# A change to a kernel

A Trainium2 kernel in Tile for eight cores. Each change is traced through the code before it is run; then its result is given, and at the end why.

## The inputs

From the reference program:

~~~python
kernel_name = 'mk_seq_preln_d1_jaxref_r4_06a885'
_drawn_inputs = setup_float32
def setup_float32(seed: int=0):
    np.random.seed(seed)
    _w = jnp.asarray
    def _L0_attn_setup():
        import jax, jax.numpy as jnp
        import numpy as np
        D_MODEL = 256
        H = 4
        DK = 128
        DV = 64
        EPS = 1e-05
        SCALE = DK ** (-0.5)
        def _delta_rule(q, k, v, beta):
            b = q.shape[0]
            qt = jnp.moveaxis(q, 1, 0)
            kt = jnp.moveaxis(k, 1, 0)
            vt = jnp.moveaxis(v, 1, 0)
            bt = jnp.moveaxis(beta, 1, 0)
            S0 = jnp.zeros((b, H, DK, DV), q.dtype)
            def step(S, inp):
                q_t, k_t, v_t, b_t = inp
                pred = jnp.einsum('bhk,bhkv->bhv', k_t, S)
                delta = (v_t - pred) * b_t[..., None]
                S = S + k_t[..., :, None] * delta[..., None, :]
                o_t = jnp.einsum('bhk,bhkv->bhv', q_t, S)
                return (S, o_t)
            _, o = jax.lax.scan(step, S0, (qt, kt, vt, bt))
            return jnp.moveaxis(o, 0, 1)
        key = jax.random.key(0)
        ks = jax.random.split(key, 8)
        w = lambda k, i, o: jax.random.normal(k, (i, o), jnp.float32) * 2.0 ** (-2.5) * (6.0 / (i + o)) ** 0.5 * 2
        return {'x': jax.random.normal(ks[0], (2, 1024, D_MODEL), jnp.float32), 'Wq': w(ks[1], D_MODEL, H * DK), 'Wk': w(ks[2], D_MODEL, H * DK), 'Wv': w(ks[3], D_MODEL, H * DV), 'Wb': w(ks[4], D_MODEL, H), 'Wg': w(ks[5], D_MODEL, H * DV), 'Wo': w(ks[6], H * DV, D_MODEL), 'norm_w': jnp.ones((DV,), jnp.float32)}
    _L0_attn_in = _L0_attn_setup()
    def _L0_ffn_setup():
        import jax, jax.numpy as jnp
        import numpy as np
        B, S, D, E, K = (4, 512, 256, 8, 2)
        H = 4 * D
        key = jax.random.key(0)
        k0, k1, k2, k3 = jax.random.split(key, 4)
        x = jax.random.normal(k0, (B, S, D), dtype=jnp.float32)
        router_w = jax.random.normal(k1, (E, D), dtype=jnp.float32) * 0.02
        w1 = jax.random.normal(k2, (E, H, D), dtype=jnp.float32) * 0.02
        w2 = jax.random.normal(k3, (E, D, H), dtype=jnp.float32) * 0.02
        return {'x': x, 'router_w': router_w, 'w1': w1, 'w2': w2}
    _L0_ffn_in = _L0_ffn_setup()
    _d = {'L0_attn_x': _L0_attn_in['x'], 'L0_attn_Wq': _L0_attn_in['Wq'], 'L0_attn_Wk': _L0_attn_in['Wk'], 'L0_attn_Wv': _L0_attn_in['Wv'], 'L0_attn_Wb': _L0_attn_in['Wb'], 'L0_attn_Wg': _L0_attn_in['Wg'], 'L0_attn_Wo': _L0_attn_in['Wo'], 'L0_attn_norm_w': _L0_attn_in['norm_w'], 'L0_ffn_router_w': _L0_ffn_in['router_w'], 'L0_ffn_w1': _L0_ffn_in['w1'], 'L0_ffn_w2': _L0_ffn_in['w2']}
    _x0 = _d['L0_attn_x']
    _d['L0_attn_x'] = jax.random.normal(jax.random.fold_in(jax.random.key(0), 1), (8, 512, 256), dtype=_x0.dtype)
    del _x0
    return _d
def setup_float32(seed=0):
    import zlib
    import numpy as np
    out = dict(_drawn_inputs(seed))
    spreads = {'L0_attn_norm_w': (1.0, 0.2)}
    factors = {}
    for name, (base, spread) in spreads.items():
        noise = np.random.default_rng([zlib.crc32(name.encode()), seed]).standard_normal(out[name].shape)
        drawn = base * np.exp(spread * noise) if base else spread * noise
        out[name] = jnp.asarray(drawn.astype(out[name].dtype))
    for name, factor in factors.items():
        out[name] = (out[name] * factor).astype(out[name].dtype)
    return out
def setup_inputs():
    return {k: jnp.asarray(v).astype(jnp.bfloat16) for k, v in setup_float32(0).items()}
~~~

## The kernel

This version passes the check below. Parts that the changes do not touch are left out, as marked.

~~~python
import numpy as np
import concourse.bass as bass
import concourse.tile as tile
from concourse import mybir
from concourse.kernels.custom_comms.operand import DstId, remote_transfer
from concourse.libnrt import PhysicalAddress, get_dma_mask_from_physical, logical_to_physical_core_id
BF = mybir.dt.bfloat16
F32 = mybir.dt.float32
F16 = mybir.dt.float16
U16 = mybir.dt.uint16
U32 = mybir.dt.uint32
I32 = mybir.dt.int32
ACT = mybir.ActivationFunctionType
OP = mybir.AluOpType
AX = mybir.AxisListType
H, DK, DV, E, CAP = 4, 128, 64, 8, 160
NCH = 4
NS = E * CAP // 128
NXI = 4
NARM = 256
NEX = 2
S0 = NEX * CAP // 128
def input_shard_spec():
    return {"L0_attn_x": (("core_a", "core_b", "hbm"), None, None)}
class Sched:
    def __init__(self, banks):
        self.free = {}
        self.done = {}
        self.banks = [(0.0, b) for b in banks]
        self.ready = []
        self.parked = {}
        self.seq = 0
        self.now = 0.0
    def add(self, gen, prio=0.0, t=0.0):
        self.ready.append([t, prio, self.seq, gen, None, 0])
        self.seq += 1
    def sig(self, key, extra=0.0):
        self.done[key] = self.now + extra
    def give(self, bank):
        self.banks.append((self.now, bank))
        self.cur[5] = 0
# ... lines 42 to 121 left out
def kernel(tc, ins, outs):
# ... lines 123 to 127 left out
    with tc.manual_schedule(), tc.tile_pool(name="cst", bufs=1) as cst, tc.tile_pool(name="big", bufs=1) as big, \
            tc.tile_pool(name="wk", bufs=4) as wk, tc.tile_pool(name="dr", bufs=1, space=bass.MemoryType.DRAM) as dr, \
            tc.tile_pool(name="ps", bufs=1, space=bass.MemoryType.PSUM) as ps:
        xt = big.tile([128, NCH, 256], BF, name="xt")
        xr = x[0].rearrange("(c p) d -> p c d", p=128)
        ca = cst.tile([128, can.shape[1]], U16, name="ca")
        c16 = cst.tile([128, cbn.shape[1]], U16, name="c16")
        wkt = big.tile([128, 2, 512], BF, name="wkt")
        wqt = big.tile([128, 2, 512], BF, name="wqt")
        wvg = big.tile([128, 2, 512], BF, name="wvg")
        wbt = big.tile([128, 2, 4], BF, name="wbt")
        wot = big.tile([128, 2, 256], BF, name="wot")
        rwt = big.tile([8, 256], BF, name="rwt")
        nwt = big.tile([128, 1], BF, name="nwt")
# ... lines 142 to 144 left out
        nc.scalar.dma_start(xt[:, 1:4], xr[:, 1:4])
        nc.sync.dma_start(ca[:], cad[:, :])
        nc.scalar.add_instruction(mybir.InstLoadActFuncSet(
            name=nc.get_next_instruction_name(), engine=mybir.EngineType.Activation, ins=[], outs=[], act_func_set_id=6))
        nc.sync.dma_start(wkt[:], kp(ins["L0_attn_Wk"]))
        nc.sync.dma_start(wbt[:], kp(ins["L0_attn_Wb"]))
        nc.sync.dma_start(c16[:], cbd[:, :])
        nc.sync.dma_start(wqt[:], kp(ins["L0_attn_Wq"]))
        nc.sync.dma_start(wvg[:, :, 0:256], kp(ins["L0_attn_Wv"]))
        nc.sync.dma_start(wvg[:, :, 256:512], kp(ins["L0_attn_Wg"]))
        nc.sync.dma_start(wot[:], kp(ins["L0_attn_Wo"]))
        nc.sync.dma_start(rwt[:], ins["L0_ffn_router_w"][:, :])
        nc.sync.dma_start(nwt[0:64], nw2)
        nc.sync.dma_start(nwt[64:128], nw2)
        w1T = [big.tile([128, 2, 1024], BF, name=f"w1T{e}") for e in range(E)]
        w2T = [big.tile([128, 8, 256], BF, name=f"w2T{e}") for e in range(E)]
        for e in range(E):
            nc.sync.dma_start_transpose(w1T[e][:], ins["L0_ffn_w1"][e])
            nc.sync.dma_start_transpose(w2T[e][:], ins["L0_ffn_w2"][e])
        ident = ca[:, 0:128].bitcast(BF)
        cf = ca[:, 128:].bitcast(F32)
        iota8, iotah, tokc, capn, eps5, eps12 = cf[:, 0:8], cf[:, 0:NS], cf[:, 16:20], cf[:, 20:28], cf[:, 28:29], cf[:, 29:30]
        cb = c16[:].bitcast(BF)
        causal, triu, ones = (cb[:, i * 128:(i + 1) * 128] for i in range(3))
        maskc = {s: c16[:, 384 + 64 * i:448 + 64 * i] for i, s in enumerate((1, 2, 4, 8, 16, 32, 64))}
        mask1t = c16[:, 832:896]
        capb = cb[:, 896:904]
        iotat = c16[:, 904:1416].bitcast(F16)
        iota16 = iotat[:, 0:128]
        x1 = big.tile([128, NCH, 256], F32, name="x1")
        xd = dr.tile([512, 256], BF, name="xd")
        tki = big.tile([128, NS], U32, name="tki")
        sw = big.tile([128, 2, NS], F32, name="sw")
        mine = big.tile([128, NCH, 256], BF, name="mine")
        x2T = big.tile([128, 2, 512], BF, name="x2T")
        oh = big.tile([128, NCH, 2, 8], BF, name="oh")
        fl = big.tile([128, NCH, 8], F32, name="fl")
        e8 = big.tile([128, NCH, 8], F32, name="e8")
        Z = big.tile([128, NCH], F32, name="Z")
        xhi = big.tile([128, NCH, 256], BF, name="xhi")
        xlo = big.tile([128, NCH, 256], BF, name="xlo")
        x2n = [big.tile([128, 256], BF, name=f"x2n{c}") for c in range(NCH)]
        Ag = big.tile([128, NCH, NEX, CAP], BF, name="Ag")
        yT = big.tile([128, 2, NS * 128], BF, name="yT")
        every = dr.tile([NCH, 128, 8, 256], BF, name="every")
        xgT = big.tile([128, 2, NS * 128], BF, name="xgT")
        wv = big.tile([128, NCH, 2], F32, name="wv")
        cnt = big.tile([128, 1], I32, name="cnt")
        xg = [big.tile([128, 256], BF, name=f"xg{s}") for s in range(NS)]
        sc = Sched([f"P{i}" for i in range(8)])
        BANK = ("bank",)
        W = lambda *k: ("wait", k)
        ANY = lambda a, v: ("any", {"ACT": a, "DVE": v})
        def pst(b, shape, name, dt=F32):
            return ps.tile(shape, dt, tag=b, bufs=1, name=name)
        def wt(shape, dt, name):
            return wk.tile(shape, dt, tag=name, bufs=4, name=name)
        def copy(e, dst, src):
            (nc.scalar.copy if e == "ACT" else nc.vector.tensor_copy)(dst, src)
        def ln(src, dst, tag):
            st, mv, l = wt([128, 6], F32, tag + "st"), wt([128, 2], F32, tag + "mv"), wt([128, 1], F32, tag + "l")
            yield "DVE", .34
            nc.vector.bn_stats(st[:], src)
            yield "DVE", .07
            nc.vector.bn_aggr(mv[:], st[:])
            yield "ACT", .14
            nc.scalar.activation(l[:], mv[:, 1:2], ACT.Ln, bias=eps5)
            yield "ACT", .14
            nc.scalar.activation(l[:], l[:], ACT.Exp, scale=-0.5)
            yield "DVE", .3
            nc.vector.tensor_scalar(dst, src, mv[:, 0:1], l[:], OP.subtract, OP.mult)
        at_cm = tc.tile_pool(name="at", bufs=1)
        at = at_cm.__enter__()
        xnT = at.tile([128, 2, 512], BF, name="xnT")
        qT = at.tile([128, H, 512], BF, name="qT")
        kn = at.tile([128, NCH, 512], BF, name="kn")
        vt = at.tile([128, NCH, 256], BF, name="vt")
        gate = at.tile([128, NCH, 256], BF, name="gate")
        per = lambda n, k=NCH: [at.tile([128, H, 128], BF, name=f"{n}{c}") for c in range(k)]
        kT, Pm, Nt, WT, Dm, DT = (per(n) for n in ("kT", "Pm", "Nt", "WT", "D", "DT"))
        LV = (2, 4, 8, 16, 32, 64)
        XI = {s: at.tile([128, NXI, H, 128], BF, tag=f"L{i}", name=f"XI{s}") for i, s in enumerate(LV)}
        rwT = at.tile([128, 2, 8], BF, name="rwT")
        l1 = at.tile([128, NCH, H], F32, name="l1")
        sv = at.tile([128, NCH, H], F32, name="sv")
        sk = at.tile([128, NCH, H], F32, name="sk")
        ss = at.tile([128, NCH, H], F32, name="ss")
        oss = at.tile([128, NCH, H], F32, name="oss")
# ... lines 233 to 250 left out
        def g_ln(c):
            yield W(f"x{c}")
            xn = wt([128, 256], BF, "xn")
            yield from ln(xt[:, c], xn[:], "a")
            b = yield "PEB", .21
            pt = pst(b, [128, 2, 128], "pt", BF)
            for k in range(2):
                nc.tensor.transpose(pt[:, k], xn[:, k * 128:k * 128 + 128], ident)
            yield "DVE", .2
            nc.vector.tensor_copy(xnT[:, :, c * 128:c * 128 + 128], pt[:])
            sc.give(b)
            sc.sig(("xnT", c))
        def g_beta():
            yield W("wb", *[("xnT", c) for c in range(NCH)])
            b = yield "PEB", .2
            psB = pst(b, [128, NCH, H], "psB")
            for c in range(NCH):
                for k in range(2):
                    nc.tensor.matmul(psB[:, c], xnT[:, k, c * 128:c * 128 + 128], wbt[:, k], start=k == 0, stop=k == 1)
            yield "DVE", .08
            nc.vector.tensor_scalar(l1[:], psB[:], -1.0, 44.0, OP.mult, OP.min)
            sc.give(b)
            yield "ACT", .14
            nc.scalar.activation(l1[:], l1[:], ACT.Exp)
# ... lines 275 to 280 left out
        def halves(ap, s, odd):
            return ap.rearrange("p h (b two s) -> p h b two s", two=2, s=s)[:, :, :, odd, :]
        def halves2(ap, s, odd):
            return ap.rearrange("p (b two s) -> p b two s", two=2, s=s)[:, :, odd, :]
        def mk(m, s):
            return m.rearrange("p (b s) -> p b s", s=s).unsqueeze(1).to_broadcast([128, H, 64 // s, s])
        def cmp_(ap, s):
            return ap.rearrange("p h (b s) -> p h b s", s=s)
        def g_k(c):
            cs = slice(c * 128, c * 128 + 128)
            yield W("wk", ("xnT", c))
            b = yield "PEB", .85
            pk = pst(b, [128, H, 128], "pk")
            for k in range(2):
                nc.tensor.matmul(pk[:].rearrange("p h d -> p (h d)"), xnT[:, k, cs], wkt[:, k], start=k == 0, stop=k == 1)
            sq = wt([128, 128], BF, "sq")
            yield "ACT", .5
            for h in range(H):
                nc.scalar.activation(sq[:], pk[:, h], ACT.Square, accum_out=ss[:, c, h:h + 1])
            yield "ACT", .14
            nc.scalar.activation(sk[:, c], ss[:, c], ACT.Ln, bias=eps12)
            yield W("l1")
            yield "DVE", .07
            nc.vector.tensor_add(sk[:, c], sk[:, c], l1[:, c])
            yield "ACT", .14
            nc.scalar.activation(sk[:, c], sk[:, c], ACT.Exp, scale=-0.5)
            e = yield ANY(1.0, .6)
            if e == "ACT":
                for h in range(H):
                    nc.scalar.mul(kn[:, c, h * 128:h * 128 + 128], pk[:, h], sk[:, c, h:h + 1])
            else:
                nc.vector.tensor_tensor(kn[:, c].rearrange("p (h d) -> p h d", h=H), pk[:],
                                        sk[:, c].unsqueeze(2).to_broadcast([128, H, 128]), OP.mult)
            sc.give(b)
            b = yield "PEB", .43
            pt = pst(b, [128, H, 128], "pkt", BF)
            for h in range(H):
                nc.tensor.transpose(pt[:, h], kn[:, c, h * 128:h * 128 + 128], ident)
            yield "DVE", .33
            nc.vector.tensor_copy(kT[c][:], pt[:])
            sc.give(b)
            sc.sig(("kT", c))
            b = yield "PEB", .43
            pg = pst(b, [128, H, 128], "pg")
            for h in range(H):
# ... lines 326 to 334 left out
            for s in LV:
# ... lines 336 to 351 left out
                if s != 64:
                    e = yield "any", {"ACT": .26, "DVE": .33}
                    copy(e, halves(Dm[c][:], s, 0), cmp_(pd[:, 0], s))
                    t0 = sc.now
                e = yield ANY(.26, .33)
                copy(e, halves(DT[c][:], s, 1), cmp_(pd[:, 1], s))
                sc.give(b)
            sc.sig(("T", c))
            if c:
                b = yield "PEB", .43
                pw = pst(b, [128, H, 128], "pw")
                for h in range(H):
                    nc.tensor.matmul(pw[:, h], kn[:, c, h * 128:h * 128 + 128], DT[c][:, h])
                yield "ACT", .48
                nc.scalar.mul(WT[c][:], pw[:], -1.0)
                sc.give(b)
                sc.sig(("WT", c))
        def g_v(c):
            cs = slice(c * 128, c * 128 + 128)
            yield W("wv", "sv", ("xnT", c))
            b = yield "PEB", .85
            pv = pst(b, [128, 512], "pv")
            for k in range(2):
                nc.tensor.matmul(pv[:], xnT[:, k, cs], wvg[:, k], start=k == 0, stop=k == 1)
            yield "DVE", .34
            nc.vector.tensor_tensor(vt[:, c].rearrange("p (h d) -> p h d", h=H), pv[:, 0:256].rearrange("p (h d) -> p h d", h=H),
                                    sv[:, c].unsqueeze(2).to_broadcast([128, H, 64]), OP.mult)
            sc.sig(("vt", c))
            eg = wt([128, 256], F32, "eg")
            yield "ACT", .26
            nc.scalar.activation(eg[:], pv[:, 256:512], ACT.Exp, scale=-1.0)
            yield "POOL", .81
            nc.gpsimd.tensor_scalar(eg[:], eg[:], 1e19, None, OP.min)
            yield "ACT", .31
            nc.scalar.activation(eg[:], eg[:], ACT.Ln, bias=1.0)
            sg = wt([128, 256], BF, "sg")
            yield "ACT", .31
            nc.scalar.activation(sg[:], eg[:], ACT.Exp, scale=-1.0)
            yield "DVE", .34
            nc.vector.tensor_tensor(gate[:, c], pv[:, 256:512], sg[:], OP.mult)
            sc.give(b)
            sc.sig(("gate", c))
        def g_q(h):
            yield W("wq", *[("xnT", c) for c in range(NCH)])
            b = yield "PEB", .85
            pq = pst(b, [128, 512], "pq")
            for k in range(2):
                nc.tensor.matmul(pq[:], wqt[:, k, h * 128:h * 128 + 128], xnT[:, k], start=k == 0, stop=k == 1)
            e = yield ANY(.48, .6)
            if e == "ACT":
                nc.scalar.mul(qT[:, h], pq[:], DK ** -0.5)
            else:
                nc.vector.tensor_scalar(qT[:, h], pq[:], DK ** -0.5, None, OP.mult)
            sc.give(b)
            sc.sig(("q", h))
        def g_p(c):
            cs = slice(c * 128, c * 128 + 128)
            yield W(("kT", c), *[("q", h) for h in range(H)])
            b = yield "PEB", .43
            pp = pst(b, [128, H, 128], "pp")
            for h in range(H):
                nc.tensor.matmul(pp[:, h], kT[c][:, h], qT[:, h, cs])
            yield "DVE", .6
            nc.vector.tensor_tensor(Pm[c][:], pp[:], causal.unsqueeze(1).to_broadcast([128, H, 128]), OP.mult)
            sc.give(b)
            sc.sig(("P", c))
        def g_rw():
            yield W("rw")
            b = yield "PEB", .1
            pr = pst(b, [128, 2, 8], "prw", BF)
            for k in range(2):
                nc.tensor.transpose(pr[:, k], rwt[:, k * 128:k * 128 + 128], ident[0:8, 0:8])
            yield "DVE", .07
            nc.vector.tensor_copy(rwT[:], pr[:])
            sc.give(b)
            sc.sig("rwT")
        st = {}
        def g_chain():
            Sb = None
            acc = None
            for c in range(NCH):
                cs = slice(c * 128, c * 128 + 128)
                yield W(("T", c), ("vt", c))
                if c == 0:
                    bs = st["bs"] = yield BANK
                b = yield BANK
                st["po", c] = b, pst(b, [128, 2, H, 64], "ch")
                ch = st["po", c][1]
                yield "PE", .21
                for h in range(H):
                    nc.tensor.matmul(ch[:, 0, h], DT[c][:, h], vt[:, c, h * 64:h * 64 + 64], start=h == 0, stop=c == 0, skip_group_check=True)
                if c:
                    yield W(("WT", c), "Sb")
                    yield "PE", .21
                    for h in range(H):
                        nc.tensor.matmul(ch[:, 0, h], WT[c][:, h], Sb[:, h], start=False, stop=True, skip_group_check=True)
                dl = wt([128, H, 64], BF, "dl")
                yield "ACT", .26
                nc.scalar.copy(dl[:], ch[:, 0])
                if acc is None:
                    acc = st["S"] = pst(bs, [128, 512], "pS")
                    pS = acc[:, 0:256].rearrange("p (h d) -> p h d", h=H)
                Sp = Sb
                if c < NCH - 1:
                    yield "PE", .21
                    for h in range(H):
                        nc.tensor.matmul(pS[:, h], kn[:, c, h * 128:h * 128 + 128], dl[:, h], start=c == 0 and h == 0, stop=c == NCH - 2,
                                         skip_group_check=True)
                    Sb = wt([128, H, 64], BF, "Sb")
                    yield "DVE", .33
                    nc.vector.tensor_copy(Sb[:], pS)
                    sc.sig("Sb")
                yield W(("P", c))
                yield "PE", .42
                if c:
                    for h in range(H):
                        nc.tensor.matmul(ch[:, 1, h], qT[:, h, cs], Sp[:, h], start=False, stop=False, skip_group_check=True)
                for h in range(H):
                    nc.tensor.matmul(ch[:, 1, h], Pm[c][:, h], dl[:, h], start=False, stop=True, skip_group_check=True)
                sc.sig(("po", c))
        def g_post(c):
            cs = slice(c * 128, c * 128 + 128)
            yield W(("po", c), ("gate", c), "wo", "rwT")
            b, ch = st["po", c]
            po = ch[:, 1]
            osq = wt([128, 64], BF, "osq")
            yield "ACT", .44
            for h in range(H):
                nc.scalar.activation(osq[:], po[:, h], ACT.Square, accum_out=oss[:, c, h:h + 1])
            yield "ACT", .14
            nc.scalar.activation(oss[:, c], oss[:, c], ACT.Ln, scale=1.0 / DV, bias=eps5)
            yield "ACT", .14
            nc.scalar.activation(oss[:, c], oss[:, c], ACT.Exp, scale=-0.5)
            og = wt([128, H * 64], BF, "og")
            yield "DVE", .52
            for h in range(H):
                hs = slice(h * 64, h * 64 + 64)
                nc.vector.scalar_tensor_tensor(og[:, hs], po[:, h], oss[:, c, h:h + 1], gate[:, c, hs], OP.mult, OP.mult)
            sc.give(b)
            b = yield "PEB", .21
            pt = pst(b, [128, 2, 128], "pot", BF)
            for k in range(2):
                nc.tensor.transpose(pt[:, k], og[:, k * 128:k * 128 + 128], ident)
            ogT = wt([128, 2, 128], BF, "ogT")
            e = yield ANY(.26, .2)
            copy(e, ogT[:], pt[:])
            sc.give(b)
            b = yield "PEB", .43
            pa = pst(b, [128, 256], "pa")
            for k in range(2):
                nc.tensor.matmul(pa[:], ogT[:, k], wot[:, k], start=k == 0, stop=k == 1)
            yield "DVE", .34
            nc.vector.tensor_add(x1[:, c], xt[:, c], pa[:])
            sc.give(b)
            sc.sig(("x1", c))
            xn = x2n[c]
            yield from ln(x1[:, c], xn[:], "f")
            nc.sync.dma_start(xd[cs, :], xn[:])
            b = yield "PEB", .21
            pt = pst(b, [128, 2, 128], "pxt", BF)
            for k in range(2):
                nc.tensor.transpose(pt[:, k], xn[:, k * 128:k * 128 + 128], ident)
            e = yield ANY(.26, .2)
            copy(e, x2T[:, :, cs], pt[:])
            sc.give(b)
            b = yield "PEB", .05
            pl = pst(b, [128, 8], "pl")
            for k in range(2):
                nc.tensor.matmul(pl[:, 0:8], x2T[:, k, cs], rwT[:, k], start=k == 0, stop=k == 1)
            mx, ix = wt([128, 8], F32, "mx"), wt([128, 8], U16, "ix")
            yield "DVE", .08
            nc.vector.max(mx[:], pl[:, 0:8])
            yield "DVE", .08
            nc.vector.max_index(ix[:], mx[:], pl[:, 0:8])
            sc.give(b)
            yield "DVE", .09, 0.0
            nc.vector.tensor_tensor(oh[:, c], ix[:, 0:2].unsqueeze(2).to_broadcast([128, 2, 8]),
                                    iota8.unsqueeze(1).to_broadcast([128, 2, 8]), OP.is_equal)
            sc.sig(("oh", c), .2)
            nm = wt([128, 1], F32, "nm")
            yield "DVE", .07
            nc.vector.tensor_scalar(nm[:], mx[:, 0:1], -1.0, None, OP.mult)
            yield "ACT", .3
            nc.scalar.activation(e8[:, c], mx[:], ACT.Exp, bias=nm[:], accum_out=Z[:, c:c + 1])
            sc.sig(("e8", c))
        def g_hilo(c):
            yield W(("x1", c))
            yield "POOL", .7
            nc.gpsimd.tensor_copy(xhi[:, c], x1[:, c])
            yield "POOL", .9
            nc.gpsimd.tensor_tensor(xlo[:, c], x1[:, c], xhi[:, c], OP.subtract)
            sc.sig(("hilo", c))
        def g_route(c0, c1):
            n = c1 - c0
            last = c1 == NCH
            cr = slice(c0, c1)
            yield W(*[("oh", c) for c in range(c1)])
            b = yield "PEB", .06 * n + .1
            pR = pst(b, [128, n + 1, 8], "pR")
            for c in range(c0, c1):
                m = 2 * (c + 1)
                for i in range(m):
                    nc.tensor.matmul(pR[:, c - c0], ones if i < 2 * c else triu, oh[:, i // 2, i % 2], start=i == 0, stop=False)
                nc.tensor.matmul(pR[:, c - c0], ones, capb, start=False, stop=True)
            if last:
                for i in range(2 * NCH):
                    nc.tensor.matmul(pR[:, n], ones, oh[:, i // 2, i % 2], start=i == 0, stop=i == 2 * NCH - 1)
            pr = pR[:, 0:n]
            sel = wt([128, n, NEX], F32, f"sel{n}")
            yield "DVE", .08, 0.0
            nc.vector.tensor_add(sel[:], oh[:, cr, 0, 0:NEX], oh[:, cr, 1, 0:NEX])
            yield "DVE", .08
            nc.vector.scalar_tensor_tensor(sel[:], pr[:, :, 0:NEX], 1.0, sel[:], OP.add, OP.mult)
            for c in range(c0, c1):
                for e in range(NEX):
                    yield "DVE", .17, 0.0
                    nc.vector.tensor_scalar(Ag[:, c, e], iotat[:, e * CAP + 1:e * CAP + CAP + 1], sel[:, c - c0, e:e + 1], None, OP.is_equal)
                sc.sig(("A", c), .2)
            yield "DVE", .08
            nc.vector.tensor_tensor(fl[:, cr], pr, capn.unsqueeze(1).to_broadcast([128, n, 8]), OP.is_ge)
            rb = wt([128, n, 8], F32, f"rb{n}")
            yield "DVE", .08
            nc.vector.scalar_tensor_tensor(rb[:], fl[:, cr], 8192.0, pr, OP.mult, OP.add)
            if last:
                yield "DVE", .08, 0.0
                nc.vector.tensor_reduce(cnt[:], pR[:, n], AX.X, OP.max)
            sc.give(b)
            tmp, slot = wt([128, n, 2, 8], F32, f"tmp{n}"), wt([128, n, 2], F32, f"slot{n}")
            hi, lo = wt([128, n, 2], I32, f"hi{n}"), wt([128, n, 2], F32, f"lo{n}")
            yield "DVE", .1
            nc.vector.tensor_tensor(tmp[:], oh[:, cr], rb[:].unsqueeze(2).to_broadcast([128, n, 2, 8]), OP.mult)
            yield "DVE", .1
            nc.vector.tensor_reduce(slot[:], tmp[:], AX.X, OP.add)
            yield "DVE", .08
            nc.vector.tensor_scalar(hi[:], slot[:], 1.0 / 128, -0.498046875, OP.mult, OP.add)
            yield "DVE", .08
            nc.vector.scalar_tensor_tensor(lo[:], hi[:], -128.0, slot[:], OP.mult, OP.add)
            Lo, Hi, HV = wt([128, n, 2, 128], F16, f"Lo{n}"), wt([128, n, 2, NS], F32, f"Hi{n}"), wt([128, n, 2, 2, NS], F16, f"HV{n}")
            yield "DVE", .1, 0.0
            nc.vector.tensor_tensor(Hi[:], hi[:].unsqueeze(3).to_broadcast([128, n, 2, NS]),
                                    iotah.unsqueeze(1).unsqueeze(1).to_broadcast([128, n, 2, NS]), OP.is_equal)
            yield "DVE", .17 * 2 * n, 0.0
            for j in range(n):
                for k in range(2):
                    nc.vector.tensor_scalar(Lo[:, j, k], iota16, lo[:, j, k:k + 1], None, OP.is_equal)
            yield W(*[("e8", c) for c in range(c0, c1)])
            yield "DVE", .3, 0.0
            nc.vector.reciprocal(Z[:, cr], Z[:, cr])
            nc.vector.tensor_tensor(HV[:, :, :, 0], Hi[:], tokc[:, cr].unsqueeze(2).unsqueeze(2).to_broadcast([128, n, 2, NS]), OP.mult)
            nc.vector.tensor_tensor(wv[:, cr], e8[:, cr, 0:2], Z[:, cr].unsqueeze(2).to_broadcast([128, n, 2]), OP.mult)
            yield "DVE", .12
            nc.vector.tensor_tensor(HV[:, :, :, 1], Hi[:], wv[:, cr].unsqueeze(3).to_broadcast([128, n, 2, NS]), OP.mult)
            if c0:
                yield W(("pI", c0))
            yield "PE", .05 * n
            pI = st["S"][:, 256:256 + 2 * NS]
            for j in range(n):
                for k in range(2):
                    nc.tensor.matmul(pI, Lo[:, j, k], HV[:, j, k].rearrange("p a s -> p (a s)"),
                                     start=False, stop=last and j == n - 1 and k == 1, skip_group_check=True)
            sc.sig(("pI", c1))
            if last:
                pI = pI.rearrange("p (a s) -> p a s", a=2)
                yield "DVE", .08, 0.0
                nc.vector.tensor_copy(tki[:], pI[:, 0])
                sc.sig("tki", .2)
                for s in range(S0, NS):
                    nc.gpsimd.indirect_dma_start(xg[s][:], None, xd[:, :], bass.IndirectOffsetOnAxis(ap=tki[:, s:s + 1], axis=0))
                yield "DVE", .08
                nc.vector.tensor_copy(sw[:], pI)
                sc.sig("sw")
                sc.give(st["bs"])
                st["worst"] = nc.values_load(cnt[0:1, 0:1], engines=[mybir.EngineType.PE, mybir.EngineType.Activation, mybir.EngineType.DVE],
                                             min_val=0, max_val=512)
        def g_mg():
            bs = []
            yield W(("A", 1))
            for e in range(NEX):
                bs.append((yield BANK))
            xp = []
            for c in range(NCH):
                yield W(("A", c))
                for e in range(NEX):
                    yield "PE", .2, (0.0 if c < NCH - 1 else .2)
                    if len(xp) <= e:
                        xp.append(pst(bs[e], [128, 2, CAP], f"xp{e}"))
                    for k in range(2):
                        nc.tensor.matmul(xp[e][:, k], x2n[c][:, k * 128:k * 128 + 128], Ag[:, c, e], start=c == 0 and k == 0, stop=c == NCH - 1,
                                         skip_group_check=True)
                    if c == NCH - 1:
                        sc.sig(("xp", e))
            for e in range(NEX):
                yield W(("xp", e))
                eng = yield "any", {"ACT": .33, "DVE": .4}, 0.0
                copy(eng, xgT[:, :, e * CAP:e * CAP + CAP], xp[e][:])
                sc.give(bs[e])
                sc.sig(("xe", e), .2)
        for k, t in (("x0", 2.5), ("x1", 2.9), ("x2", 2.9), ("x3", 2.9), ("ca", 3.1), ("wk", 4.8), ("wb", 4.9), ("cb", 6.0), ("wq", 6.6), ("wv", 7.4), ("rw", 9.0)):
            sc.done[k] = t
        sc.add(g_pool())
        for c in range(NCH):
            sc.add(g_ln(c), -1 + .1 * c)
        sc.add(g_beta(), -.2)
        for c in range(NCH):
            sc.add(g_k(c), .01 * c)
        for c in range(NCH):
            sc.add(g_v(c), 1.5 + .3 * c)
        for h in range(H):
            sc.add(g_q(h), 2.0)
        for c in range(NCH):
            sc.add(g_p(c), 2.5 + .3 * c)
        sc.add(g_rw(), 1.0)
        sc.add(g_chain(), -.5)
        for c in range(NCH):
            sc.add(g_post(c), .1 + .1 * c)
            sc.add(g_hilo(c), 1)
        sc.add(g_route(0, 2), .2)
        sc.add(g_route(2, 4), 0)
        sc.add(g_mg(), .2)
        if True:
            Pts = []
            def g_gather(s):
                yield W("tki")
                yield "POOL", .96, 2.2
                b = yield "PEB", .13
                pt = pst(b, [128, 2, 128], "pxg", BF)
                for k in range(2):
                    nc.tensor.transpose(pt[:, k], xg[s][:, k * 128:k * 128 + 128], ident)
                yield "DVE", .2
                f = max(0, NEX * CAP - s * 128)
                nc.vector.tensor_copy(xgT[:, :, s * 128 + f:s * 128 + 128], pt[:, :, f:128])
                sc.give(b)
                sc.sig(("xg", s))
            def g_pt():
                yield W("sw")
                for s in range(NS):
                    yield "DVE", .33, 0.0
                    if s % 4 == 0:
                        Pts.append(at.tile([128, 4, 512], BF, tag=f"L{3 + s // 4}", name=f"Pt{s // 4}"))
                    nc.vector.tensor_scalar(Pts[s // 4][:, s % 4], iotat, sw[:, 0, s:s + 1], sw[:, 1, s:s + 1], OP.is_equal, OP.mult)
                    sc.sig(("Pt", s), .2)
            def g_exp(e):
                es = slice(e * CAP, e * CAP + CAP)
                yield W(*([("xe", e)] if e < NEX else [("xg", s) for s in range(e * CAP // 128, -(-(e + 1) * CAP // 128))]))
                hT = at.tile([128, 8, CAP], BF, tag=f"L{e % 3}", name="hT")
                for g in ((0, 1, 2), (3, 4, 5), (6, 7)):
                    b = yield "PEB", .166 * len(g), 0.0
                    ph = pst(b, [128, 3, CAP], "ph")
                    for j, ht in enumerate(g):
# ... lines 701 to 713 left out
            def g_gelu(e, g, b, ph, hT):
                yield "ACT", .15 * len(g)
                nc.scalar.activation(hT[:, g[0]:g[-1] + 1], ph[:, 0:len(g)], ACT.Gelu)
                sc.give(b)
                sc.sig(("h", e, g[0]))
# ... lines 719 to 732 left out
            def g_tr(s):
                yield W(*[("y", e) for e in range(s * 128 // CAP, -(-(s + 1) * 128 // CAP))])
                b = yield "PEB", .13
                pt = pst(b, [128, 2, 128], "pyt", BF)
                for k in range(2):
                    nc.tensor.transpose(pt[:, k], yT[:, k, s * 128:s * 128 + 128], ident)
                ys = wk.tile([128, 256], BF, tag="ys", name="ys")
                st["ys", s] = ys
                yield "DVE", .2
                nc.vector.tensor_copy(ys[:], pt[:].rearrange("p k d -> p (k d)"))
                sc.give(b)
                sc.sig(("ys", s))
            def g_comb():
                yield W("seed")
                for s in range(NS):
                    yield W(("Pt", s), ("ys", s))
                    for c in range(NCH):
                        yield "PE", .13, (0.2 if s == NS - 1 else 0.0)
                        nc.tensor.matmul(pO[c // 2][:, c % 2], Pts[s // 4][:, s % 4, c * 128:c * 128 + 128], st["ys", s][:], start=False, stop=s == NS - 1, skip_group_check=True)
                        if s == NS - 1:
                            sc.sig(("fin", c))
# ... lines 754 to 763 left out
            with tc.If(st["worst"] > CAP):
                wo = big.tile([128, NCH, 2, 8], F32, name="wo")
                wov = big.tile([128, NCH, 8], F32, name="wov")
                hds = [at.tile([128, 4, 512], BF, tag=f"L{i}", name=f"hd{i}") for i in range(2)]
# ... lines 768 to 775 left out
                sA, sB, sC, sD, sE = (tc.alloc_semaphore(f"ovf{i}") for i in range(5))
                with tc.tile_critical(name="overflow", done={(sE, NCH): [*pO, x1, x2T, wov, *hds, *w1T, *w2T, *phs, *pyt]}):
                    for c in range(NCH):
                        nc.vector.tensor_copy(x1[:, c], acc(c)).then_inc(sD, 1)
                    for e in range(E):
                        for ht in range(8):
# ... lines 782 to 792 left out
                        for c in range(NCH):
# ... lines 794 to 796 left out
                            for ht in range(8):
                                m = nc.tensor.matmul(pyt[c][:], hd[ht][:, c * 128:c * 128 + 128], w2T[e][:, ht], start=ht == 0, stop=ht == 7, skip_group_check=True)
                            m.then_inc(sC, 1)
                            nc.vector.wait_ge(sC, i + 1)
                            nc.vector.wait_ge(sD, i + 1)
                            nc.vector.scalar_tensor_tensor(x1[:, c], pyt[c][:], wov[:, c, e:e + 1], x1[:, c], OP.mult, OP.add).then_inc(sD, 1)
                    nc.vector.wait_ge(sD, NCH * E + NCH)
                    for c in range(NCH):
                        nc.vector.tensor_copy(acc(c), x1[:, c]).then_inc(sE, 1)
            for c in range(NCH):
                copy("DVE" if c % 2 else "ACT", mine[:, c], pO[c // 2][:, c % 2])
            dst = out.rearrange("r (c p) d -> c p r d", p=128)
            with tc.collective(replica_groups=[list(range(8))], shared_outs=[every[:]], sems=NCH) as cc:
                for arm in tc.SwitchCoreId([mybir.EngineType.Pool, mybir.EngineType.SP, mybir.EngineType.Activation], n=NARM):
                    rank = arm.logical % 8
                    phys = [logical_to_physical_core_id(arm.logical - rank + r, arm.node_id_4, trn_type="TRN2") for r in range(8)]
                    mask = [get_dma_mask_from_physical(p, phys[0]) for p in phys]
                    to = PhysicalAddress.from_phys(phys[0])
                    if not rank:
                        cc.wait_entry_barrier(synchronizes=[])
                    for c in range(NCH):
                        if rank:
                            cc.remote_dma_fused([remote_transfer(
                                dst_ids=[DstId(rid=to.rid, pnc=to.pnc)], dma_engine_mask=mask[rank], remote_sem=cc.sems[c].sem,
                                src=mine[:, c], dst=every[c, :, rank])])
                        else:
                            cc.wait_inc(cc.sems[c], sum(bin(m).count("1") for m in mask[1:]), acquire=[every[c]])
                            if c == 0:
                                nc.scalar.dma_start(out[0].rearrange("(c p) d -> p c d", p=128), mine[:])
                            nc.sync.dma_start(dst[c, :, 1:4], every[c, :, 1:4])
                            nc.scalar.dma_start(dst[c, :, 4:8], every[c, :, 4:8])
            at_cm.__exit__(None, None, None)
~~~

## The check

Each version is built for the chip and then run in the instruction-level simulator with its race detector on. The run must end, and the outputs must be finite and agree with the reference within bounds. A version can fail by a data race, a semaphore race, a deadlock, NaN or inf, wrong values, a read of memory that it has not written, or a refusal by the build. The simulator fills memory that was never written with NaN and refuses most reads of bytes that still belong to an earlier tile. Tile gives a tile its slot at its first write; tiles of one tag take their slots in the order in which the code first writes them, while other ready work may be reordered; a deadlock over slots is found when the kernel is built.

## Change 1, to the kernel above

~~~diff
--- before.py
+++ after.py
@@ -175,18 +175,18 @@
         xd = dr.tile([512, 256], BF, name="xd")
         tki = big.tile([128, NS], U32, name="tki")
         sw = big.tile([128, 2, NS], F32, name="sw")
-        mine = big.tile([128, NCH, 256], BF, name="mine")
         x2T = big.tile([128, 2, 512], BF, name="x2T")
         oh = big.tile([128, NCH, 2, 8], BF, name="oh")
         fl = big.tile([128, NCH, 8], F32, name="fl")
         e8 = big.tile([128, NCH, 8], F32, name="e8")
         Z = big.tile([128, NCH], F32, name="Z")
         xhi = big.tile([128, NCH, 256], BF, name="xhi")
+        mine = xhi
         xlo = big.tile([128, NCH, 256], BF, name="xlo")
         x2n = [big.tile([128, 256], BF, name=f"x2n{c}") for c in range(NCH)]
         Ag = big.tile([128, NCH, NEX, CAP], BF, name="Ag")
         yT = big.tile([128, 2, NS * 128], BF, name="yT")
-        every = dr.tile([NCH, 128, 8, 256], BF, name="every")
+        every = big.tile([128, 7, NCH, 256], BF, name="every")
         xgT = big.tile([128, 2, NS * 128], BF, name="xgT")
         wv = big.tile([128, NCH, 2], F32, name="wv")
         cnt = big.tile([128, 1], I32, name="cnt")
@@ -197,8 +197,8 @@
         ANY = lambda a, v: ("any", {"ACT": a, "DVE": v})
         def pst(b, shape, name, dt=F32):
             return ps.tile(shape, dt, tag=b, bufs=1, name=name)
-        def wt(shape, dt, name):
-            return wk.tile(shape, dt, tag=name, bufs=4, name=name)
+        def wt(shape, dt, name, bufs=4):
+            return wk.tile(shape, dt, tag=name, bufs=bufs, name=name)
         def copy(e, dst, src):
             (nc.scalar.copy if e == "ACT" else nc.vector.tensor_copy)(dst, src)
         def ln(src, dst, tag):
@@ -293,8 +293,8 @@
             pk = pst(b, [128, H, 128], "pk")
             for k in range(2):
                 nc.tensor.matmul(pk[:].rearrange("p h d -> p (h d)"), xnT[:, k, cs], wkt[:, k], start=k == 0, stop=k == 1)
-            sq = wt([128, 128], BF, "sq")
-            yield "ACT", .5
+            sq = wt([128, 128], BF, "sq", 1)
+            yield "ACT", 1.0
             for h in range(H):
                 nc.scalar.activation(sq[:], pk[:, h], ACT.Square, accum_out=ss[:, c, h:h + 1])
             yield "ACT", .14
@@ -377,14 +377,14 @@
             nc.vector.tensor_tensor(vt[:, c].rearrange("p (h d) -> p h d", h=H), pv[:, 0:256].rearrange("p (h d) -> p h d", h=H),
                                     sv[:, c].unsqueeze(2).to_broadcast([128, H, 64]), OP.mult)
             sc.sig(("vt", c))
-            eg = wt([128, 256], F32, "eg")
+            eg = wt([128, 256], F32, "eg", 2)
             yield "ACT", .26
             nc.scalar.activation(eg[:], pv[:, 256:512], ACT.Exp, scale=-1.0)
             yield "POOL", .81
             nc.gpsimd.tensor_scalar(eg[:], eg[:], 1e19, None, OP.min)
             yield "ACT", .31
             nc.scalar.activation(eg[:], eg[:], ACT.Ln, bias=1.0)
-            sg = wt([128, 256], BF, "sg")
+            sg = wt([128, 256], BF, "sg", 2)
             yield "ACT", .31
             nc.scalar.activation(sg[:], eg[:], ACT.Exp, scale=-1.0)
             yield "DVE", .34
@@ -475,7 +475,7 @@
             b, ch = st["po", c]
             po = ch[:, 1]
             osq = wt([128, 64], BF, "osq")
-            yield "ACT", .44
+            yield "ACT", .79
             for h in range(H):
                 nc.scalar.activation(osq[:], po[:, h], ACT.Square, accum_out=oss[:, c, h:h + 1])
             yield "ACT", .14
@@ -483,10 +483,17 @@
             yield "ACT", .14
             nc.scalar.activation(oss[:, c], oss[:, c], ACT.Exp, scale=-0.5)
             og = wt([128, H * 64], BF, "og")
-            yield "DVE", .52
-            for h in range(H):
-                hs = slice(h * 64, h * 64 + 64)
-                nc.vector.scalar_tensor_tensor(og[:, hs], po[:, h], oss[:, c, h:h + 1], gate[:, c, hs], OP.mult, OP.mult)
+            if c < NCH - 1:
+                yield "POOL", .7
+                gv = gate[:, c].rearrange("p (h d) -> p h d", h=H)
+                nc.gpsimd.tensor_tensor(gv, gv, oss[:, c].unsqueeze(2).to_broadcast([128, H, 64]), OP.mult)
+                yield "DVE", .34
+                nc.vector.tensor_tensor(og[:].rearrange("p (h d) -> p h d", h=H), po, gv, OP.mult)
+            else:
+                yield "DVE", .78
+                for h in range(H):
+                    hs = slice(h * 64, h * 64 + 64)
+                    nc.vector.scalar_tensor_tensor(og[:, hs], po[:, h], oss[:, c, h:h + 1], gate[:, c, hs], OP.mult, OP.mult)
             sc.give(b)
             b = yield "PEB", .21
             pt = pst(b, [128, 2, 128], "pot", BF)
@@ -496,16 +503,15 @@
             e = yield ANY(.26, .2)
             copy(e, ogT[:], pt[:])
             sc.give(b)
-            b = yield "PEB", .43
+            b = yield "PEB", .6
             pa = pst(b, [128, 256], "pa")
-            for k in range(2):
-                nc.tensor.matmul(pa[:], ogT[:, k], wot[:, k], start=k == 0, stop=k == 1)
-            yield "DVE", .34
-            nc.vector.tensor_add(x1[:, c], xt[:, c], pa[:])
-            sc.give(b)
-            sc.sig(("x1", c))
+            nc.tensor.matmul(pa[:], ident, xt[:, c], start=True, stop=False)
+            for k in range(2):
+                nc.tensor.matmul(pa[:], ogT[:, k], wot[:, k], start=False, stop=k == 1)
             xn = x2n[c]
-            yield from ln(x1[:, c], xn[:], "f")
+            yield from ln(pa[:], xn[:], "f")
+            st["pa", c] = b, pa
+            sc.sig(("pa", c))
             nc.sync.dma_start(xd[cs, :], xn[:])
             b = yield "PEB", .21
             pt = pst(b, [128, 2, 128], "pxt", BF)
@@ -533,12 +539,21 @@
             nc.vector.tensor_scalar(nm[:], mx[:, 0:1], -1.0, None, OP.mult)
             yield "ACT", .3
             nc.scalar.activation(e8[:, c], mx[:], ACT.Exp, bias=nm[:], accum_out=Z[:, c:c + 1])
+            st["ne8"] = st.get("ne8", 0) + 1
+            if st["ne8"] == NCH:
+                nc.scalar.add_instruction(mybir.InstLoadActFuncSet(
+                    name=nc.get_next_instruction_name(), engine=mybir.EngineType.Activation, ins=[], outs=[], act_func_set_id=10))
+                yield "ACT", 1.3, -1.3
             sc.sig(("e8", c))
         def g_hilo(c):
-            yield W(("x1", c))
-            yield "POOL", .7
+            yield W(("pa", c))
+            b, pa = st["pa", c]
+            yield "ACT", .26
+            nc.scalar.copy(x1[:, c], pa[:])
+            sc.give(b)
+            yield "POOL", .35
             nc.gpsimd.tensor_copy(xhi[:, c], x1[:, c])
-            yield "POOL", .9
+            yield "POOL", .62
             nc.gpsimd.tensor_tensor(xlo[:, c], x1[:, c], xhi[:, c], OP.subtract)
             sc.sig(("hilo", c))
         def g_route(c0, c1):
@@ -586,14 +601,17 @@
             nc.vector.tensor_scalar(hi[:], slot[:], 1.0 / 128, -0.498046875, OP.mult, OP.add)
             yield "DVE", .08
             nc.vector.scalar_tensor_tensor(lo[:], hi[:], -128.0, slot[:], OP.mult, OP.add)
-            Lo, Hi, HV = wt([128, n, 2, 128], F16, f"Lo{n}"), wt([128, n, 2, NS], F32, f"Hi{n}"), wt([128, n, 2, 2, NS], F16, f"HV{n}")
+            Lo, Hi, HV = wt([128, n, 2, 128], F16, f"Lo{n}", 2), wt([128, n, 2, NS], F32, f"Hi{n}"), wt([128, n, 2, 2, NS], F16, f"HV{n}")
             yield "DVE", .1, 0.0
             nc.vector.tensor_tensor(Hi[:], hi[:].unsqueeze(3).to_broadcast([128, n, 2, NS]),
                                     iotah.unsqueeze(1).unsqueeze(1).to_broadcast([128, n, 2, NS]), OP.is_equal)
-            yield "DVE", .17 * 2 * n, 0.0
             for j in range(n):
                 for k in range(2):
-                    nc.vector.tensor_scalar(Lo[:, j, k], iota16, lo[:, j, k:k + 1], None, OP.is_equal)
+                    if last:
+                        yield "DVE", .17, 0.0
+                    else:
+                        yield "POOL", .45, 0.0
+                    (nc.vector if last else nc.gpsimd).tensor_scalar(Lo[:, j, k], iota16, lo[:, j, k:k + 1], None, OP.is_equal)
             yield W(*[("e8", c) for c in range(c0, c1)])
             yield "DVE", .3, 0.0
             nc.vector.reciprocal(Z[:, cr], Z[:, cr])
@@ -664,7 +682,7 @@
         sc.add(g_chain(), -.5)
         for c in range(NCH):
             sc.add(g_post(c), .1 + .1 * c)
-            sc.add(g_hilo(c), 1)
+            sc.add(g_hilo(c), .3)
         sc.add(g_route(0, 2), .2)
         sc.add(g_route(2, 4), 0)
         sc.add(g_mg(), .2)
@@ -818,11 +836,11 @@
                         if rank:
                             cc.remote_dma_fused([remote_transfer(
                                 dst_ids=[DstId(rid=to.rid, pnc=to.pnc)], dma_engine_mask=mask[rank], remote_sem=cc.sems[c].sem,
-                                src=mine[:, c], dst=every[c, :, rank])])
+                                src=mine[:, c], dst=every[:, rank - 1, c])])
                         else:
-                            cc.wait_inc(cc.sems[c], sum(bin(m).count("1") for m in mask[1:]), acquire=[every[c]])
+                            cc.wait_inc(cc.sems[c], sum(bin(m).count("1") for m in mask[1:]), acquire=[every[:, :, c]])
                             if c == 0:
                                 nc.scalar.dma_start(out[0].rearrange("(c p) d -> p c d", p=128), mine[:])
-                            nc.sync.dma_start(dst[c, :, 1:4], every[c, :, 1:4])
-                            nc.scalar.dma_start(dst[c, :, 4:8], every[c, :, 4:8])
+                            nc.sync.dma_start(dst[c, :, 1:4], every[:, 0:3, c])
+                            nc.scalar.dma_start(dst[c, :, 4:8], every[:, 3:7, c])
             at_cm.__exit__(None, None, None)
~~~

### Trace

1. The diff, in order.
 - `mine = xhi`; the 2048-byte `mine` tile goes.
 - `every` moves from DRAM `[4,128,8,256]` to SBUF `[128,7,4,256]`, 14336 bytes a partition.
 - `wt` takes `bufs`: `sq` 1, `eg` 2, `sg` 2, `Lo2` 2. Some costs in yields change.
 - `g_post`: gate scaled in place on POOL for c = 0..2; the residual enters `pa` by an identity matmul; `ln` reads `pa`; the bank is kept in `st["pa", c]`; signal `("x1", c)` becomes `("pa", c)`.
 - A table load, set 10, after the fourth `e8`.
 - `g_hilo`: ACT copies `pa` to `x1` and gives the bank; priority .3.
 - `g_route`: `Lo` of the first call on POOL.
 - Collective: SBUF indices `every[:, rank - 1, c]`, `every[:, 0:3, c]`, `every[:, 3:7, c]`.

2. Alias `mine`/`xhi`. `g_hilo` writes `xhi[:, c]`, then reads it for `xlo`. Its other reader is presumably in `g_seed`, left out. The new write is `copy(..., mine[:, c], pO[c // 2][:, c % 2])`, traced after the scheduled work and the `If`. It names the same tile, so earlier reads are tracked as WAR. Could a chunk's residual be lost? The accumulator must be complete before that copy reads it, and its seed is an input of that sum. Closed on the printed lines.

3. Space. Sizes are padded to 32 bytes, for the version before.
 - cst: `ca` 384 (30 fp32 columns used), `c16` 2848: 3232.
 - big: weights `w1T`, `w2T` 65536; `xt` and the three projections 8192; `wot`, `rwt`, `wbt`, `nwt` 1600; `x1` 4096; `mine`, `x2T`, `xhi`, `xlo`, `x2n` 10240; `Ag` 2560; `yT`, `xgT`, `xg` 15360; small ones with `wo` and `wov` 1024: 108608.
 - at: 14336 + 24576 + 24576 + 352 = 63840.
 - wk: about 27776, with `eg` 4096, `Lo2` 4096, `sq` 1024, `sg` 2048.
 The sum is 203456. Change: +14336 - 2048 - 768 - 2048 - 1024 - 2048 = +6400, giving 209856. The Trainium skill puts the usable part near 208 KiB, so about 3,000 bytes remain for unseen tiles in lines 233-250 and `g_k`. The total fits as far as printed; the hidden tiles leave a risk that cannot be summed.

4. `sq`, one slot. Four ACT writes happen inside one step after `yield "ACT", 1.0`; nobody reads the tile. The next chunk's first write follows them on the same engine. Closed.

5. `Lo2`: both route calls have n = 2, so the tag has two tiles in all and two slots. Closed.

6. `eg` and `sg`, two slots and four chunks. Could `eg` of chunk 2 be first written before chunk 0's last read is emitted? That would block ACT ahead of the Ln that frees the slot. Chunk 0: ACT .26, POOL .81, ACT .31, ACT .31, about 1.7 in all. Chunk 2 needs two further PE steps of .85, its `vt` product on DVE, then ACT, at priority 2.1 against 1.5. If smaller priority values go first, as the values -1 for `g_ln` suggest, chunk 0's pending Ln or gate product wins each time both are ready. For `sg`, chunk 2 must pass its own DVE `vt` step and POOL step before its `sg` write, while chunk 0's gate product has the better priority on DVE. A long run of more urgent DVE work could upset this; `run` and `start` are left out, so it stays a possibility, not a finding.

7. `pa`. `nc.tensor.matmul(pa[:], ident, xt[:, c], start=True, stop=False)`: bf16 [128,128] and [128,256], output 1024 bytes in one bank; then two matmuls with start=False. The group gives x + attention in fp32, as the add did. `bn_stats` and the final `tensor_scalar` each read one PSUM input, which VectorE may do.

8. Does the ACT copy of `pa` collide with the DVE reads? The Trainium skill says that even reads by two engines on one bank and quadrant collide. `sc.sig(("pa", c))` follows the emission of the `ln` steps, and both engines access the one tile `pa`; Tile orders same-bank accesses of two engines within a tensor. The next tile on that bank comes only after `sc.give(b)` in `g_hilo`, after the copy is emitted. Closed.

9. Banks. `g_post` now asks for `pxt` and `pl` while `pa` is held: up to four held. `g_hilo(c)` needs only the signal and ACT to give one back, never a bank, so no circular wait. `("x1", c)` had one printed waiter, `g_hilo`, and that moved. `g_seed` is unseen.

10. Gate on POOL: `gv` bf16 in SBUF, `oss` fp32 broadcast in SBUF; no PSUM operand. `W(("gate", c))` precedes it and the following DVE product reads `gv` with `po`, one PSUM input. One extra bf16 rounding, finite and small. `Lo` on POOL also has only SBUF operands: fp16 iota and fp32 `[128,1]` scalars.

11. Table load. At `st["ne8"] == 4`, every `g_post` has emitted its Ln and Exp; each needs its gate and `kT` chain, so `g_v` and `g_k` are past their Exp as well. What follows on ACT is copy, in every set, and Gelu. Whether set 10 holds Gelu is not stated by the Trainium skill; the `e8` signal still fires after the yield.

12. Collective. Rank 1 writes `every[:, 0, c]`, rank 4 `[:, 3, c]`, rank 7 `[:, 6, c]`, each [128,256]. Output rows 1:4 read 0:3, rows 4:8 read 3:7: [128,3,256] and [128,4,256], matching `dst`. The waited count still sums masks 1..7, and `acquire=[every[:, :, c]]` covers exactly the bytes read. Row 0 comes from `mine`.

13. Could an early remote write hit SBUF that rank 0 still uses, as `synchronizes=[]` names nothing? `every` has its own tag in `big`, opened before `at` and open to the end; no printed line touches those bytes before. Remote writes beside rank 0's transposes: all the data go into core 0, and its arm sends none, so the data writes close none of the Trainium skill's cycles. Closed.

14. Weighing: no certain fault is found. What remains is the thin space margin and the order of `eg`/`sg` slots, both resting on unseen lines. The riskiest new access is the remote write into SBUF `every`, closed by its own slot and by `wait_inc` with `acquire=[every[:, :, c]]`. The forecast is a pass.

Verdict before the run: it passes the check (chance of passing: 77 in 100).

### Result

The version deadlocked.

~~~text
concourse.bass_interp.DeadlockException: Deadlock detected!
Tile eg_519 (needed by I-540, InstActivation from kernel.py::382) is waiting for a slot of tag 'eg' (without tag= or offset=, a tile's tag is its name) of pool 'wk' (bufs=2); all of that tag's slots are held by eg_480, eg_494.
Tile px_572 (needed by I-573, InstMatmult from kernel.py::340) is waiting for a slot of tag 'P7' of pool 'ps' (bufs=1); all of that tag's slots are held by pd_520.
If the tiles on a line above must be live at the same time, raise bufs= for their tag or give some of them another tag.
Core 0, ins I-542, InstActivation from kernel.py::386 deadlocked waiting for instruction I-540, InstActivation from kernel.py::382 to start in instruction I-542
Core 0, ins I-551, InstTensorCopy from kernel.py::203 deadlocked waiting for instruction I-542, InstActivation from kernel.py::386 to start in instruction I-551
Core 0, ins I-561, InstTensorCopy from kernel.py::203 deadlocked waiting for instruction I-551, InstTensorCopy from kernel.py::203 to start in instruction I-561
Core 0, ins I-563, InstTensorCopy from kernel.py::203 deadlocked waiting for instruction I-561, InstTensorCopy from kernel.py::203 to start in instruction I-563
Core 0, ins I-571, InstActivation from kernel.py::389 deadlocked waiting for instruction I-542, InstActivation from kernel.py::386 to complete in instruction I-571
Core 0, ins I-571, InstActivation from kernel.py::389 deadlocked waiting for instruction I-563, InstTensorCopy from kernel.py::203 to start in instruction I-571
Core 0, ins I-574, InstMatmult from kernel.py::340 deadlocked waiting for instruction I-573, InstMatmult from kernel.py::340 to start in instruction I-574
Core 0, ins I-575, InstMatmult from kernel.py::340 deadlocked waiting for instruction I-573, InstMatmult from kernel.py::340 to start in instruction I-575
Core 0, ins I-575, InstMatmult from kernel.py::340 deadlocked waiting for instruction I-574, InstMatmult from 
~~~

## Trying a fix

Step 6 raised this danger only as a possibility. The message has `eg_519`, first written by the Exp I-540 (line 382), needing a slot while `eg_480` and `eg_494` hold both. On ACT, I-542 (the Ln, 386) waits behind I-540, then copies I-551, I-561, I-563, and I-571 (the second Exp, 389), the last reader of an earlier `eg`. So the slot can be freed only behind its waiter: `eg` with `bufs` 2 set it off. `px_572` on `P7` is likely a consequence, `pd_520` being held by queued copies. The report is cut at I-575. Three `eg` tiles are needed: no fourth line 382 stands in the ACT chain up to I-571. `sg` was cut likewise; writing its value straight into `gate[:, c]` removes that tag and pays for the third `eg` slot.

~~~diff
--- before.py
+++ after.py
@@ -378,5 +378,5 @@
                                     sv[:, c].unsqueeze(2).to_broadcast([128, H, 64]), OP.mult)
             sc.sig(("vt", c))
-            eg = wt([128, 256], F32, "eg", 2)
+            eg = wt([128, 256], F32, "eg", 3)
             yield "ACT", .26
             nc.scalar.activation(eg[:], pv[:, 256:512], ACT.Exp, scale=-1.0)
@@ -385,9 +385,8 @@
             yield "ACT", .31
             nc.scalar.activation(eg[:], eg[:], ACT.Ln, bias=1.0)
-            sg = wt([128, 256], BF, "sg", 2)
             yield "ACT", .31
-            nc.scalar.activation(sg[:], eg[:], ACT.Exp, scale=-1.0)
+            nc.scalar.activation(gate[:, c], eg[:], ACT.Exp, scale=-1.0)
             yield "DVE", .34
-            nc.vector.tensor_tensor(gate[:, c], pv[:, 256:512], sg[:], OP.mult)
+            nc.vector.tensor_tensor(gate[:, c], pv[:, 256:512], gate[:, c], OP.mult)
             sc.give(b)
             sc.sig(("gate", c))
~~~

I-540 gets its slot, so I-542 through I-571 can run and free an earlier `eg` before the fourth. The third slot adds 1024 bytes and dropping `sg` takes 1024 away: the total stays 209856. `gate` is bf16 like `sg`, so rounding is unchanged, and the product is in place element by element. Remaining risks are a later fault that the deadlock hid, such as table set 10 or the SBUF `every`. A pass is likelier than not. Chance of passing: 77 in 100.

The patched version passed the check.

The run confirms that three `eg` slots, with `sg` gone, clear the deadlock; the patched version was not run on a chip. The patch cures the fault and gives up one `eg` slot of the saving. The `gate[:, c]` hunk was not run alone, so a need for it is not proven. Three slots for four chunks still rest on the emitted order; a fourth in the same `wt` call would not.

## Why change 1 failed

The rule comes from the message and from Tile's slot handling: a tile takes a slot at its first write, the slot comes back after the tile's last reader, and under `tc.manual_schedule()`, which this kernel opens, an engine's emitted order is kept. When every slot of the tag is held, a first write must therefore not stand, on its engine, ahead of the reader that would free its slot or of an instruction which that reader waits for. Before the change `wt` gave `eg` four slots for its four tiles, so no `eg` ever waited, whatever the order on ACT.

On a chip. The build stops while the instructions are being ordered, so no program exists and nothing reaches a chip.

The trace in hindsight. Step 6 stood at the right place and left it as "a possibility, not a finding"; step 14 then forecast a pass. Step 6 assumed that priorities keep chunk 0's Ln ahead of chunk 2's first Exp. The printed code shows that otherwise is possible: `yield "POOL", .81` takes a chunk off ACT between its Exp and Ln, so an idle ACT can take another chunk's Exp whatever its priority. Nothing in the `wt` calls makes a third `g_v` wait for a free slot; the `W("wv", "sv", ("xnT", c))` wait does not mention `eg`. The two-slot count against four generators was visible. The exact order depends on `run`, which is left out.

Step 6 also speaks of "the Ln that frees the slot"; the last reader of `eg` is the `sg` Exp after that Ln, so the slot is held longer than the step says. Its `sg` argument rests on priorities too, though there the last reader is on DVE and not on ACT. Step 9 found no circular wait over banks and did not consider ACT itself stalling. Step 3's open margin was not the obstacle: the patched version has the same printed total and passes.

To carry over. When a tag's `bufs` falls below the number of generators that use it, look at each first write that needs a slot used before. Under `tc.manual_schedule()` it may not be emitted on an in-order engine ahead of the last reader that would free that slot, or ahead of an instruction on the same engine which that reader waits for. Look most closely where a yield to another engine lies between an earlier tile's first write and its last reader. A first write that still finds a free slot may come before an earlier tile's last reader.
